# A change to a kernel

A Trainium2 kernel in raw Bass. Each change is traced through the code before it is run; then its result is given, and at the end why.

## The inputs

From the reference program:

~~~python
kernel_name = 'mk_gnn_preln_d2_gnn_r64_27f813'
~~~

The reference program's inputs, by name, type and shape:

~~~text
x: float32 [256, 1024]
src: int32 [8448]
dst: int32 [8448]
edge_weight: float32 [8448]
L0_gnn_W_hh: float32 [2048, 1024]
L0_gnn_b_hh: float32 [1024]
L0_gnn_W_oo: float32 [2048, 1024]
L0_gnn_b_oo: float32 [1024]
L0_gnn_W_ho: float32 [2048, 1024]
L0_gnn_b_ho: float32 [1024]
L0_gnn_W_a: float32 [1024, 1]
L0_gnn_b_a: float32 [1]
L0_gnn_W_hn: float32 [2048, 1024]
L0_gnn_b_hn: float32 [1024]
L0_gnn_W_on: float32 [2048, 1024]
L0_gnn_b_on: float32 [1024]
L1_gnn_bias: float32 [1024]
~~~

## The kernel

This version passes the check below.

~~~python
import concourse.bass as bass
from concourse import mybir
from contextlib import ExitStack
P = 128
N = 256
NT = N // P
D = 1024
KC = D // P
HALF = 512
E = 8448
ET = E // P
NH = 64
GT = 6
OO_TILES = 5
HO0 = 1 + OO_TILES
HO_TILES = ET - HO0
PAIRS = HO_TILES // (2 * GT)
UNITS = 10
WSLOTS = 4
STEP = WSLOTS
RING = 3
SLOTS = 2 * GT
NEG = -3.0e38
EPS = 1e-5
CAST = 1056
def gnn_block(nc, x, edge_ids, dst_row, edge_w, weights, bias_rows, b_oo, w_a, b_a, l1_bias, out):
    f32, f32r, bf16, i32 = mybir.dt.float32, mybir.dt.float32r, mybir.dt.bfloat16, mybir.dt.int32
    ALU = mybir.AluOpType
    ACT = mybir.ActivationFunctionType
    AX = mybir.AxisListType
    h_rows = nc.dram_tensor("h_rows", (N, D), f32, kind="Internal").ap()
    p_ho = nc.dram_tensor("p_ho", (N, D), f32, kind="Internal").ap()
    q_ho = nc.dram_tensor("q_ho", (N, D), f32, kind="Internal").ap()
    p_oo = nc.dram_tensor("p_oo", (N, D), f32, kind="Internal").ap()
    q_oo = nc.dram_tensor("q_oo", (N, D), f32, kind="Internal").ap()
    by_tile = lambda t: t.rearrange("(a p) d -> p a d", p=P)
    ctx = ExitStack()
    with ctx:
        sb = lambda name, shape, dt: ctx.enter_context(nc.sbuf_tensor(name, shape, dt))
        pb = lambda name, shape, dt: ctx.enter_context(nc.psum_tensor(name, shape, dt))
        sem = lambda name: ctx.enter_context(nc.semaphore(name))
        def shared(*makes):
            with ExitStack() as part:
                return [part.enter_context(nc.sbuf_tensor(*m)) for m in makes]
        _, hsh, hsl = shared(("t_low", [P, 2, NT, D], f32), ("hsh", [P, 2, KC, P], f32r),
                             ("hsl", [P, 2, KC, P], f32r))
        T = sb("T", [P, 4, NT, D], f32)
        AT, Wd, h2, h2T, x1 = shared(("AT", [P, NT, N], f32), ("Wd", [P, NT, N], f32), ("h2", [P, NT, N], f32),
                                     ("h2T", [P, NT, N], f32), ("x1", [P, NT, D], f32))
        W = sb("W", [P, WSLOTS, D], f32)
        Wh = sb("Wh", [P, WSLOTS, D], f32r)
        Wl = sb("Wl", [P, WSLOTS, D], f32r)
        hTh = sb("hTh", [P, KC, N], f32r)
        hTl = sb("hTl", [P, KC, N], f32r)
        xs, h = shared(("xs", [P, NT, D], f32), ("h", [P, NT, D], f32))
        G = sb("G", [P, SLOTS, D], f32)
        wa = sb("wa", [P, D], f32)
        brep = sb("brep", [P, D], f32)
        brow = sb("brow", [4, D], f32)
        sel = sb("sel", [4, 4, P], f32)
        ids = sb("ids", [P, ET, 2], i32)
        idf = sb("idf", [P, ET, 2], f32)
        ew = sb("ew", [P, ET], f32)
        ewh = sb("ewh", [P, ET], f32r)
        ewl = sb("ewl", [P, ET], f32r)
        stage_p = sb("stage_p", [P, 2 * GT], i32)
        stage_q = sb("stage_q", [P, 2 * GT], i32)
        stage_h = sb("stage_h", [P, 2], i32)
        dstb = sb("dstb", [P, E], bf16)
        eqT = sb("eqT", [P, 2, NT, GT * P], bf16)
        negm = sb("negm", [P, NT, GT * P], bf16)
        ident = sb("ident", [P, P], f32)
        iota = sb("iota", [P, N], f32)
        pid = sb("pid", [P, NT], f32)
        zero = sb("zero", [P, HALF], bf16)
        bar = sb("bar", [P, 1], f32)
        st = sb("st", [P, NT, 2, 6], f32)
        mv = sb("mv", [P, NT, 2], f32)
        sd = sb("sd", [P, NT], f32)
        rs = sb("rs", [P, NT], f32)
        nb = sb("nb", [P, NT], f32)
        epst = sb("epst", [P, 1], f32)
        lg = sb("lg", [P, 2, GT], f32)
        lg0 = sb("lg0", [P, 1], f32)
        mx = sb("mx", [P, 2, NT], f32)
        mres = sb("mres", [P, 2, NT], f32)
        msp = sb("msp", [P, NT, 3], bf16)
        mg = sb("mg", [P, GT], f32)
        ed = sb("ed", [P, 2, GT + NT], f32)
        ex = sb("ex", [P, 2, GT + NT], f32)
        exh = sb("exh", [P, 2, GT], f32r)
        exl = sb("exl", [P, 2, GT], f32r)
        ohd = sb("ohd", [P, RING, N], f32r)
        ohs = sb("ohs", [P, RING, N], bf16)
        R = sb("R", [P, RING, 4, N], f32r)
        A = sb("A", [P, NT, N], f32)
        den = sb("den", [P, NT], f32)
        psG = pb("psG", [P, 4, HALF], f32)
        psB = pb("psB", [P, 2, HALF], f32)
        psA = pb("psA", [P, NT, N], f32)
        psW = pb("psW", [P, NT, N], f32)
        psM = psB[:, 0, GT // 2 * P:GT // 2 * P + 3 * GT]
        rowsB = psB[:, :, 0:GT // 2 * P]
        s_x, s_ids, s_ew, s_wa, s_small, s_dstb = map(sem, ("x_in", "ids_in", "ew_in", "wa_in", "small_in", "dstb_in"))
        s_w = [sem(f"w_in{i}") for i in range(WSLOTS)]
        s_hi, s_lo, s_wused = sem("w_high_made"), sem("w_low_made"), sem("w_used")
        s_hTl, s_hsTl = sem("hT_low"), sem("hsT_low")
        s_ohs, s_prod = sem("src_onehot"), sem("src_products")
        s_lb = sem("l1_bias_in")
        s_const, s_pool = sem("const_made"), sem("pool_step")
        s_hst, s_hg = sem("h_stored"), [sem("hsrc_in"), sem("hdst_in")]
        s_tab = [sem("p_ho_stored"), sem("q_ho_stored"), sem("p_oo_stored"), sem("q_oo_stored")]
        s_gp = [sem(f"p_rows{i}") for i in range(SLOTS)]
        s_gq = [sem(f"q_rows{i}") for i in range(SLOTS)]
        s_claim = sem("slot_claimed")
        s_used = sem("rows_used")
        s_v, s_a, s_t = sem("vector_step"), sem("scalar_step"), sem("tensor_step")
        s_h, s_hT, s_hTc = sem("h_made"), sem("hT_made"), sem("hT_copied")
        s_hsT, s_hsTc = sem("hsT_made"), sem("hsT_copied")
        s_evac = sem("unit_copied")
        s_hTd, s_ewh = sem("hT_copied_too"), sem("weights_high")
        s_hh = sem("hh_logit")
        s_lg, s_bc, s_m, s_mg = sem("logits_ready"), sem("logit_rows"), sem("max_ready"), sem("edge_max")
        s_ed, s_ex = sem("exp_in"), sem("exp_out")
        s_oh, s_ohu = sem("onehot_ready"), sem("onehot_used")
        s_acc = sem("group_added")
        s_boo = sem("b_oo_added")
        s_AT, s_ATc, s_up = sem("AT_made"), sem("AT_copied"), sem("update_made")
        s_Wd, s_st2, s_sd2, s_nb2, s_h2 = sem("Wd_copied"), sem("var2"), sem("std2"), sem("norm2"), sem("h2_made")
        s_h2T, s_h2Tc, s_y, s_o, s_out = sem("h2T_made"), sem("h2T_copied"), sem("y_made"), sem("out_ready"), sem("out_stored")
        s_var, s_sd, s_nb = sem("var1"), sem("std1"), sem("norm1")
        s_ind = sem("onehotT_ready")
        s_rowsok = sem("rows_claimed")
        block = ctx.enter_context(nc.Block())
        @block.sync
        def _(sp):
            for t in range(NT):
                sp.dma_start(xs[:, t, :], by_tile(x)[:, t, :]).then_inc(s_x, 16)
            sp.dma_start(ids[:, :, :], edge_ids).then_inc(s_ids, 16)
            def load(v, s):
                row = (v * WSLOTS + s) * P
                sp.dma_start(W[:, s, :], weights[bass.ds(row, P), :]).then_inc(s_w[s], 16)
            for s in range(WSLOTS):
                load(0, s)
            sp.dma_start(ew[:, :], edge_w).then_inc(s_ew, 16)
            sp.dma_start(brow[:, :], bias_rows).then_inc(s_small, 16)
            sp.dma_start(bar[:, :], b_a.broadcast_to((P, 1))).then_inc(s_small, 16)
            for s in range(WSLOTS):
                sp.wait_ge(s_lo, s + 1)
                load(1, s)
            sp.dma_start(wa[:, :], w_a.broadcast_to((P, D))).then_inc(s_wa, 16)
            sp.dma_start(brep[:, :], b_oo.broadcast_to((P, D))).then_inc(s_wa, 16)
            with sp.Fori(2, UNITS * KC // WSLOTS) as v:
                for s in range(WSLOTS):
                    sp.wait_ge(s_lo, v * WSLOTS + s + 1 - WSLOTS)
                    load(v, s)
            sp.wait_ge(s_boo, NT)
            sp.dma_start(brep[:, :], l1_bias.broadcast_to((P, D))).then_inc(s_lb, 16)
            sp.wait_ge(s_lo, UNITS * KC)
            sp.dma_start(x1[:, :, :], by_tile(x)).then_inc(s_lb, 16)
            for t in range(NT):
                sp.wait_ge(s_o, t + 1)
                sp.dma_start(by_tile(out)[:, t, :], x1[:, t, :]).then_inc(s_out, 16)
            sp.wait_ge(s_out, 16 * NT)
        @block.gpsimd
        def _(pool):
            nc.gpsimd.memset(ident[:, :], 0.0).then_inc(s_pool, 1)
            nc.gpsimd.memset(sel[:, :, :], 0.0).then_inc(s_pool, 1)
            nc.gpsimd.memset(zero[:, :], 0.0)
            nc.gpsimd.memset(epst[:, :], EPS)
            nc.gpsimd.memset(A[:, :, :], 0.0)
            nc.gpsimd.memset(mx[:, 1, :], NEG)
            nc.gpsimd.iota(iota[:, :], pattern=[[1, N]], base=0, channel_multiplier=0,
                           allow_small_or_imprecise_dtypes=True)
            nc.gpsimd.iota(pid[:, :], pattern=[[P, NT]], base=0, channel_multiplier=1,
                           allow_small_or_imprecise_dtypes=True)
            pool.wait_ge(s_pool, 2)
            nc.gpsimd.affine_select(out=ident[:, :], in_=ident[:, :], compare_op=ALU.not_equal, fill=1.0, base=0,
                                    pattern=[[-1, P]], channel_multiplier=1)
            nc.gpsimd.affine_select(out=sel[:, :, :], in_=sel[:, :, :], compare_op=ALU.not_equal, fill=1.0, base=0,
                                    pattern=[[-1, 4], [0, P]], channel_multiplier=1).then_inc(s_const, 1)
            pool.wait_ge(s_ids, 16)
            nc.gpsimd.tensor_copy(stage_h[:, :], ids[:, 0, :])
            nc.gpsimd.tensor_copy(stage_p[:, :], ids[:, HO0:HO0 + 2 * GT, 0])
            nc.gpsimd.tensor_copy(stage_q[:, :], ids[:, HO0:HO0 + 2 * GT, 1])
            nc.gpsimd.tensor_copy(idf[:, :, :], ids[:, :, :]).then_inc(s_pool, 1)
            pool.wait_ge(s_pool, 3)
            pool.wait_ge(s_hst, 16)
            for c in range(2):
                nc.gpsimd.indirect_dma_start(out=G[:, SLOTS - 2 + c, :], out_offset=None, in_=h_rows,
                                             in_offset=bass.IndirectOffsetOnAxis(ap=stage_h[:, c:c + 1], axis=0)
                                             ).then_inc(s_hg[c], 16)
            for c in range(E // CAST):
                pool.dma_start(dstb[:, c * CAST:(c + 1) * CAST],
                               dst_row[:, c * CAST:(c + 1) * CAST].broadcast_to((P, CAST))).then_inc(s_dstb, 16)
            def p_rows(slot, table):
                nc.gpsimd.indirect_dma_start(out=G[:, slot, :], out_offset=None, in_=table,
                                             in_offset=bass.IndirectOffsetOnAxis(ap=stage_p[:, slot:slot + 1], axis=0)
                                             ).then_inc(s_gp[slot], 16)
            def q_rows(lap, slot, table):
                pool.wait_ge(s_gp[slot], 16 * (lap + 1))
                pool.sem_inc(s_claim, 1)
                nc.gpsimd.indirect_dma_start(out=G[:, slot, :], out_offset=None, in_=table,
                                             in_offset=bass.IndirectOffsetOnAxis(ap=stage_q[:, slot:slot + 1], axis=0),
                                             compute_op=ALU.add).then_inc(s_gq[slot], 16)
            LAG = 3
            def pair(i, first, last):
                n0 = SLOTS * i
                for j in range(SLOTS):
                    if not first:
                        pool.wait_ge(s_used, n0 + j + 1 - SLOTS)
                        pool.sem_inc(s_claim, 1)
                    elif j == 0:
                        pool.wait_ge(s_tab[0], 16)
                        pool.wait_ge(s_hT, 4)
                    elif j == SLOTS - 2:
                        pool.wait_ge(s_hsT, 4)
                    p_rows(j, p_ho)
                    if j == LAG - 1 and not first:
                        for k in range(SLOTS):
                            pool.wait_ge(s_gq[k], 16 * i)
                        pool.sem_inc(s_claim, 1)
                        nc.gpsimd.tensor_copy(stage_q[:, :], ids[:, bass.ds(HO0 + n0, SLOTS), 1]
                                              ).then_inc(s_pool, 1)
                        pool.wait_ge(s_pool, 3 + 2 * i)
                        pool.sem_inc(s_claim, 1)
                    if j >= LAG:
                        if first and j == LAG:
                            pool.wait_ge(s_tab[1], 16)
                        q_rows(i, j - LAG, q_ho)
                for k in range(SLOTS - LAG, SLOTS):
                    q_rows(i, k, q_ho)
                if not last:
                    nc.gpsimd.tensor_copy(stage_p[:, :], ids[:, bass.ds(HO0 + n0 + SLOTS, SLOTS), 0]
                                          ).then_inc(s_pool, 1)
                    pool.wait_ge(s_pool, 4 + 2 * i)
                    pool.sem_inc(s_claim, 1)
            pair(0, True, False)
            with pool.Fori(1, PAIRS - 1) as i:
                pair(i, False, False)
            pair(PAIRS - 1, False, True)
            nc.gpsimd.tensor_copy(stage_p[:, 0:OO_TILES], ids[:, 1:HO0, 0]).then_inc(s_pool, 1)
            for k in range(SLOTS):
                pool.wait_ge(s_gq[k], 16 * PAIRS)
            nc.gpsimd.tensor_copy(stage_q[:, 0:OO_TILES], ids[:, 1:HO0, 1]).then_inc(s_pool, 1)
            pool.wait_ge(s_pool, 3 + 2 * (PAIRS - 1) + 2)
            pool.wait_ge(s_tab[2], 16)
            pool.wait_ge(s_tab[3], 16)
            for j in range(OO_TILES):
                pool.wait_ge(s_used, HO_TILES + j + 1 - SLOTS)
                p_rows(j, p_oo)
            for j in range(OO_TILES):
                q_rows(PAIRS, j, q_oo)
        @block.scalar
        def _(act):
            steps = [0]
            def done(ins):
                steps[0] += 1
                ins.then_inc(s_a, 1)
                act.wait_ge(s_a, steps[0])
            act.wait_ge(s_var, NT)
            act.wait_ge(s_const, 1)
            nc.scalar.activation(sd[:, :], mv[:, :, 1], ACT.Sqrt, bias=epst[:, 0:1]).then_inc(s_sd, 1)
            for t in range(NT):
                act.wait_ge(s_nb, 1)
                nc.scalar.activation(h[:, t, :], xs[:, t, :], ACT.Relu, bias=nb[:, t:t + 1],
                                     scale=rs[:, t:t + 1]).then_inc(s_h, 1)
            act.wait_ge(s_h, NT)
            act.dma_start(by_tile(h_rows), h[:, :, :]).then_inc(s_hst, 16)
            def high(q, slot, lap, first=False):
                act.wait_ge(s_w[slot], 16 * (lap + 1))
                if not first:
                    act.wait_ge(s_wused, q - WSLOTS + 1)
                nc.scalar.copy(Wh[:, slot, :], W[:, slot, :]).then_inc(s_hi, 1)
            def highs(q0, q1):
                for q in range(q0, q1):
                    high(q, q % WSLOTS, q // WSLOTS, first=q < WSLOTS)
            def evac(u, banks):
                act.wait_ge(s_wused, KC * (u + 1))
                for dst, src in banks:
                    nc.scalar.copy(dst, src).then_inc(s_evac, 1)
            def banks_to(tile):
                return [(tile[:, b // 2, b % 2 * HALF:(b % 2 + 1) * HALF], psG[:, b, :]) for b in range(4)]
            highs(0, 2)
            for b in range(4):
                act.wait_ge(s_hT, b + 1)
                nc.scalar.copy(hTh[:, 2 * b:2 * b + 2, :], psG[:, b, :].rearrange("p (k n) -> p k n", n=N)
                               ).then_inc(s_hTc, 1)
            highs(2, 4)
            act.wait_ge(s_ew, 16)
            nc.scalar.copy(ewh[:, :], ew[:, :]).then_inc(s_ewh, 1)
            highs(4, KC + 3)
            evac(0, banks_to(T[:, 0, :, :]))
            act.wait_ge(s_evac, 4)
            act.dma_start(by_tile(p_ho), T[:, 0, :, :]).then_inc(s_tab[0], 16)
            for r in range(4):
                act.wait_ge(s_hsT, r + 1)
                nc.scalar.copy(hsh[:, r // 2, 4 * (r % 2):4 * (r % 2) + 4, :],
                               psB[:, r % 2, :].rearrange("p (k e) -> p k e", e=P)).then_inc(s_hsTc, 1)
            highs(KC + 3, 2 * KC + 3)
            evac(1, banks_to(T[:, 1, :, :]))
            act.wait_ge(s_evac, 8)
            act.dma_start(by_tile(q_ho), T[:, 1, :, :]).then_inc(s_tab[1], 16)
            highs(2 * KC + 3, 4 * KC)
            def exps(g, par):
                act.wait_ge(s_ed, g + 1)
                nc.scalar.activation(ex[:, par, :], ed[:, par, :], ACT.Exp).then_inc(s_ex, 1)
            def products(g, par, tile0, k0, k1, parts=(0, 1, 2, 3)):
                for k in range(k0, k1):
                    act.wait_ge(s_ohs, g * GT + k + 1)
                    col = bass.ds(tile0 + k, 1)
                    for q in parts:
                        val = (exh[:, par, k:k + 1], exl[:, par, k:k + 1], ewh[:, col], ewl[:, col])[q]
                        last = nc.scalar.activation(R[:, k % RING, q, :], ohs[:, k % RING, :], ACT.Copy,
                                                    scale=val.bitcast(f32))
                    last.then_inc(s_prod, 1)
            def step(g, par, tile0):
                q0, lap = 4 * KC + (g + 1) * STEP, g + 2 * STEP + 1
                products(g, par, tile0, 0, 3)
                high(q0, 0, lap)
                products(g, par, tile0, 3, 4)
                high(q0 + 1, 1, lap)
                products(g, par, tile0, 4, 5)
                exps(g + 1, 1 - par)
                products(g, par, tile0, 5, GT)
                high(q0 + 2, 2, lap)
                high(q0 + 3, 3, lap)
            highs(4 * KC, 4 * KC + STEP)
            exps(0, 0)
            step(0, 0, HO0)
            step(1, 1, HO0 + GT)
            act.wait_ge(s_tab[0], 16)
            act.wait_ge(s_tab[1], 16)
            evac(4, banks_to(T[:, 0, :, :]))
            with act.Fori(1, PAIRS - 1) as j:
                for r in range(2):
                    step(2 * j + r, r, HO0 + (2 * j + r) * GT)
                act.wait_ge(s_wused, KC * (j + 5))
                for b in range(4):
                    nc.scalar.copy(T[:, bass.ds(j, 1), b // 2, b % 2 * HALF:(b % 2 + 1) * HALF].rearrange("p a d -> p (a d)"),
                                   psG[:, b, :]).then_inc(s_evac, 1)
            act.dma_start(by_tile(p_oo), T[:, 0, :, :]).then_inc(s_tab[2], 16)
            act.wait_ge(s_boo, NT)
            act.dma_start(by_tile(q_oo), T[:, 1, :, :]).then_inc(s_tab[3], 16)
            g = 2 * PAIRS - 2
            products(g, 0, HO0 + g * GT, 0, 3)
            highs(8 * KC + STEP, 8 * KC + 6)
            products(g, 0, HO0 + g * GT, 3, 5)
            exps(g + 1, 1)
            products(g, 0, HO0 + g * GT, 5, GT)
            highs(8 * KC + 6, 9 * KC)
            act.wait_ge(s_tab[2], 16)
            evac(8, [(T[0:NH, 0, 0, b * HALF:(b + 1) * HALF], psG[0:NH, b, :]) for b in range(2)])
            highs(9 * KC, 9 * KC + STEP)
            g += 1
            products(g, 1, HO0 + g * GT, 0, 3)
            highs(9 * KC + STEP, 9 * KC + 6)
            products(g, 1, HO0 + g * GT, 3, 5)
            exps(g + 1, 0)
            products(g, 1, HO0 + g * GT, 5, GT)
            highs(9 * KC + 6, 10 * KC)
            evac(9, [(T[NH:P, 0, 0, b * HALF:(b + 1) * HALF], psG[NH:P, b, :]) for b in range(2)]
                 + banks_to(T[:, 0, :, :])[2:])
            products(g + 1, 0, 0, 0, GT, parts=(2, 3))
            for j in range(NT):
                act.wait_ge(s_AT, j + 1)
                nc.scalar.copy(AT[:, j, :], psB[:, j, 0:N]).then_inc(s_ATc, 1)
            act.wait_ge(s_ohu, GT * (2 * PAIRS + 1))
            nc.scalar.copy(Wd[:, :, :], psW[:, :, :]).then_inc(s_Wd, 1)
            for t in range(NT):
                act.wait_ge(s_st2, t + 1)
                nc.scalar.activation(sd[:, t:t + 1], mv[:, t, 1:2], ACT.Sqrt, bias=epst[:, 0:1]).then_inc(s_sd2, 1)
                act.wait_ge(s_nb2, t + 1)
                nc.scalar.activation(h2[:, t, :], x1[:, t, 0:N], ACT.Relu, bias=nb[:, t:t + 1],
                                     scale=rs[:, t:t + 1]).then_inc(s_h2, 1)
            for t in range(NT):
                act.wait_ge(s_h2T, t + 1)
                nc.scalar.copy(h2T[:, :, t * P:(t + 1) * P], psB[:, t, 0:N].rearrange("p (j n) -> p j n", n=P)
                               ).then_inc(s_h2Tc, 1)
        @block.vector
        def _(dve):
            steps = [0]
            def chain(ins):
                steps[0] += 1
                ins.then_inc(s_v, 1)
                dve.wait_ge(s_v, steps[0])
            def norm(rows, t, var_sem):
                for b in range(2):
                    chain(nc.vector.bn_stats(st[:, t, b, :], rows[:, t, b * HALF:(b + 1) * HALF]))
                nc.vector.bn_aggr(mv[:, t, :], st[:, t, :, :].rearrange("p b s -> p (b s)")).then_inc(var_sem, 1)
            for t in range(NT):
                dve.wait_ge(s_x, 16 * NT)
                norm(xs, t, s_var)
            dve.wait_ge(s_sd, 1)
            chain(nc.vector.reciprocal(rs[:, :], sd[:, :]))
            nc.vector.scalar_tensor_tensor(out=nb[:, :], in0=mv[:, :, 0], scalar=-1.0, in1=rs[:, :],
                                           op0=ALU.mult, op1=ALU.mult).then_inc(s_nb, 1)
            def low(q, slot):
                dve.wait_ge(s_hi, q + 1)
                nc.vector.tensor_tensor(Wl[:, slot, :], W[:, slot, :], Wh[:, slot, :].bitcast(f32), ALU.subtract
                                        ).then_inc(s_lo, 1)
            def lows(q0, q1):
                for q in range(q0, q1):
                    low(q, q % WSLOTS)
            for b in range(4):
                dve.wait_ge(s_hTc, b + 1)
                nc.vector.tensor_tensor(hTl[:, 2 * b:2 * b + 2, :], psG[:, b, :].rearrange("p (k n) -> p k n", n=N),
                                        hTh[:, 2 * b:2 * b + 2, :].bitcast(f32), ALU.subtract).then_inc(s_hTl, 1)
            lows(0, KC + 2)
            for r in range(4):
                dve.wait_ge(s_hsTc, r + 1)
                nc.vector.tensor_tensor(hsl[:, r // 2, 4 * (r % 2):4 * (r % 2) + 4, :],
                                        psB[:, r % 2, :].rearrange("p (k e) -> p k e", e=P),
                                        hsh[:, r // 2, 4 * (r % 2):4 * (r % 2) + 4, :].bitcast(f32), ALU.subtract
                                        ).then_inc(s_hsTl, 1)
            dve.wait_ge(s_ewh, 1)
            chain(nc.vector.tensor_tensor(ewl[:, :], ew[:, :], ewh[:, :].bitcast(f32), ALU.subtract))
            lows(KC + 2, 2 * KC)
            dve.wait_ge(s_wa, 32)
            dve.wait_ge(s_small, 32)
            dve.wait_ge(s_const, 1)
            dve.wait_ge(s_pool, 3)
            dve.wait_ge(s_dstb, E // CAST * 16)
            CH = 13
            def rows(lap, par, k0, k1):
                for k in range(k0, k1):
                    slot = par * GT + k
                    dve.wait_ge(s_gq[slot], 16 * (lap + 1))
                    nc.vector.scalar_tensor_tensor(out=G[:, slot, :], in0=G[:, slot, :], scalar=0.0, in1=wa[:, :],
                                                   op0=ALU.max, op1=ALU.mult, accum_out=lg[:, par, k:k + 1]
                                                   ).then_inc(s_used, 1)
            def logits(g, par, n_used):
                dve.wait_ge(s_used, n_used)
                nc.vector.tensor_scalar(lg[:, par, :], lg[:, par, :], bar[:, 0:1], None, ALU.add).then_inc(s_lg, 1)
            def post1(g, par, base, tile0):
                for c in range(NT):
                    dve_in = dstb[:, bass.ds(tile0 * P, GT * P)]
                    nc.vector.tensor_scalar(eqT[:, par, c, :], dve_in, pid[:, c:c + 1], None, ALU.is_equal
                                            ).then_inc(s_ind, 1)
                    nc.vector.tensor_scalar(negm[:, c, :], dve_in, pid[:, c:c + 1], NEG, ALU.not_equal, ALU.mult
                                            ).then_inc(s_v, 1)
                dve.wait_ge(s_v, base + 2)
                dve.wait_ge(s_bc, g + 1)
                dve.sem_inc(s_rowsok, 1)
                for c in range(NT):
                    nc.vector.tensor_tensor_reduce(
                        out=negm[:, c, :].rearrange("p (a e) -> p a e", a=2), in0=rowsB,
                        in1=negm[:, c, :].rearrange("p (a e) -> p a e", a=2), scale=1.0,
                        scalar=mx[:, 1 - par, c:c + 1], op0=ALU.add, op1=ALU.max,
                        accum_out=mx[:, par, c:c + 1]).then_inc(s_v, 1)
                dve.wait_ge(s_v, base + 4)
                nc.vector.tensor_tensor(ed[:, par, GT:GT + NT], mx[:, 1 - par, :], mx[:, par, :], ALU.subtract
                                        ).then_inc(s_v, 1)
                nc.vector.tensor_copy(msp[:, :, 0], mx[:, par, :]).then_inc(s_v, 1)
                dve.wait_ge(s_v, base + 6)
                nc.vector.tensor_tensor(mres[:, 0, :], mx[:, par, :], msp[:, :, 0], ALU.subtract).then_inc(s_v, 1)
                dve.wait_ge(s_v, base + 7)
                nc.vector.tensor_copy(msp[:, :, 1], mres[:, 0, :]).then_inc(s_v, 1)
                dve.wait_ge(s_v, base + 8)
                nc.vector.tensor_tensor(mres[:, 1, :], mres[:, 0, :], msp[:, :, 1], ALU.subtract).then_inc(s_v, 1)
                dve.wait_ge(s_v, base + 9)
                nc.vector.tensor_copy(msp[:, :, 2], mres[:, 1, :]).then_inc(s_m, 1)
            def post2(g, par, base):
                dve.wait_ge(s_mg, g + 1)
                nc.vector.tensor_reduce(mg[:, :], psM.rearrange("p (t s) -> p t s", s=3), AX.X, ALU.add
                                        ).then_inc(s_v, 1)
                dve.wait_ge(s_v, base + 10)
                nc.vector.tensor_tensor(ed[:, par, 0:GT], lg[:, par, :], mg[:, :], ALU.subtract).then_inc(s_ed, 1)
            def post3(g, par, base):
                dve.wait_ge(s_ex, g + 1)
                nc.vector.tensor_copy(exh[:, par, :], ex[:, par, 0:GT]).then_inc(s_v, 1)
                dve.wait_ge(s_v, base + 11)
                nc.vector.tensor_tensor(exl[:, par, :], ex[:, par, 0:GT], exh[:, par, :].bitcast(f32), ALU.subtract
                                        ).then_inc(s_v, 1)
                dve.wait_ge(s_v, base + 12)
            def onehot(g, tile0, k, par=0, first=False, parts=()):
                r = k % RING
                if not (first and k < RING):
                    dve.wait_ge(s_ohu, g * GT + k + 1 - RING)
                col = bass.ds(tile0 + k, 1)
                nc.vector.tensor_scalar(ohs[:, r, :], iota[:, :], idf[:, col, 0], None, ALU.is_equal
                                        ).then_inc(s_ohs, 1)
                for q in parts:
                    val = (exh[:, par, k:k + 1], exl[:, par, k:k + 1])[q]
                    nc.vector.tensor_scalar(R[:, r, q, :], iota[:, :], idf[:, col, 0], val.bitcast(f32),
                                            ALU.is_equal, ALU.mult)
                nc.vector.tensor_scalar(ohd[:, r, :], iota[:, :], idf[:, col, 1], None, ALU.is_equal
                                        ).then_inc(s_oh, 1)
            def add(g, par, first=False):
                dve.wait_ge(s_ohu, GT * (g + 1))
                if not first:
                    dve.wait_ge(s_acc, g)
                for c in range(NT):
                    last = nc.vector.scalar_tensor_tensor(out=A[:, c, :], in0=A[:, c, :],
                                                          scalar=ex[:, par, GT + c:GT + c + 1], in1=psA[:, c, :],
                                                          op0=ALU.mult, op1=ALU.add)
                last.then_inc(s_acc, 1)
            base0 = steps[0]
            def vbase(g):
                return base0 + g * (CH - 1)
            def step(g, par, row, chunks, tile0_next=None, first=False, second=False):
                tile0 = HO0 + g * GT
                nxt, at = 1 - par, vbase(g + 1)
                def lowered(n):
                    for q, slot in chunks[n]:
                        low(q, slot)
                lowered(0)
                row(0)
                if not first:
                    add(g - 1, nxt, second)
                onehot(g, tile0, 0, first=first)
                post1(g + 1, nxt, at, tile0 + GT if tile0_next is None else tile0_next)
                onehot(g, tile0, 1, first=first)
                onehot(g, tile0, 2, first=first)
                lowered(1)
                row(1)
                onehot(g, tile0, 3)
                row(2)
                post2(g + 1, nxt, at)
                onehot(g, tile0, 4)
                row(3)
                onehot(g, tile0, 5)
                lowered(2)
                row(4)
                post3(g + 1, nxt, at)
                lowered(3)
                row(5)
            def loop_step(g, j, par, **more):
                step(g, par, lambda k: rows(j + 1, par, k, k + 1),
                     [[(4 * KC + g * STEP + s, s)] for s in range(STEP)], **more)
                logits(g + 2, par, (g + 3) * GT)
            for k in range(GT):
                lows(2 * KC + 3 * k, min(2 * KC + 3 * k + 3, 4 * KC))
                rows(0, 0, k, k + 1)
            logits(0, 0, GT)
            dve.wait_ge(s_wused, KC * 4)
            nc.vector.scalar_tensor_tensor(out=psG[:, 0:2, :].rearrange("p b d -> p (b d)"),
                                           in0=psG[:, 0:2, :].rearrange("p b d -> p (b d)"), scalar=0.0,
                                           in1=wa[:, :], op0=ALU.max, op1=ALU.mult,
                                           accum_out=lg0[:, 0:1]).then_inc(s_hh, 1)
            for k in range(2):
                rows(0, 1, k, k + 1)
            post1(0, 0, vbase(0), HO0)
            for k in range(2, 4):
                rows(0, 1, k, k + 1)
            post2(0, 0, vbase(0))
            for k in range(4, GT):
                rows(0, 1, k, k + 1)
            logits(1, 1, 2 * GT)
            post3(0, 0, vbase(0))
            loop_step(0, 0, 0, first=True)
            loop_step(1, 0, 1, second=True)
            with dve.Fori(1, PAIRS - 1) as j:
                loop_step(2 * j, j, 0)
                loop_step(2 * j + 1, j, 1)
            pieces = lambda q: [[(q + 2 * n + m, (2 * n + m) % WSLOTS) for m in range(2)] for n in range(STEP)]
            dve.wait_ge(s_evac, 8 + 4 * 2)
            for t in range(NT):
                nc.vector.tensor_tensor(T[:, 1, t, :], T[:, 1, t, :], brep[:, :], ALU.add).then_inc(s_boo, 1)
            pieces = lambda q: [[(q + 2 * n + m, (2 * n + m) % WSLOTS) for m in range(2)] for n in range(STEP)]
            g = 2 * PAIRS - 2
            def last_rows(k):
                if k == 0:
                    nc.vector.tensor_copy(lg[:, 0, 0:1], lg0[:, :]).then_inc(s_used, 1)
                    return
                dve.wait_ge(s_gq[k - 1], 16 * (PAIRS + 1))
                nc.vector.scalar_tensor_tensor(out=G[:, k - 1, :], in0=G[:, k - 1, :], scalar=0.0, in1=wa[:, :],
                                               op0=ALU.max, op1=ALU.mult, accum_out=lg[:, 0, k:k + 1]
                                               ).then_inc(s_used, 1)
            step(g, 0, last_rows, pieces(8 * KC))
            logits(g + 2, 0, HO_TILES + GT)
            step(g + 1, 1, lambda k: None, pieces(9 * KC), tile0_next=0)
            add(g + 1, 1)
            g = 2 * PAIRS
            for k in range(GT):
                onehot(g, 0, k, parts=(0, 1))
            add(g, 0)
            steps[0] = vbase(g + 1)
            dve.wait_ge(s_acc, g + 1)
            dve.wait_ge(s_acc, g + 1)
            chain(nc.vector.tensor_reduce(den[:, :], A[:, :, :], AX.X, ALU.add))
            chain(nc.vector.tensor_scalar(den[:, :], den[:, :], 0.5, None, ALU.max))
            chain(nc.vector.reciprocal(den[:, :], den[:, :]))
            dve.wait_ge(s_evac, 8 + 4 * 4 + 6)
            dve.wait_ge(s_lb, 32)
            for t in range(NT):
                dve.wait_ge(s_up, t + 1)
                prod = psG[:, 2 * t:2 * t + 2, :].rearrange("p b d -> p (b d)")
                chain(nc.vector.scalar_tensor_tensor(out=G[:, t, :], in0=prod, scalar=den[:, t:t + 1],
                                                     in1=T[:, 0, t, :], op0=ALU.mult, op1=ALU.add))
                chain(nc.vector.scalar_tensor_tensor(out=x1[:, t, :], in0=G[:, t, :], scalar=0.0, in1=x1[:, t, :],
                                                     op0=ALU.max, op1=ALU.add))
                norm(x1, t, s_st2)
            for t in range(NT):
                dve.wait_ge(s_sd2, t + 1)
                chain(nc.vector.reciprocal(rs[:, t:t + 1], sd[:, t:t + 1]))
                nc.vector.scalar_tensor_tensor(out=nb[:, t:t + 1], in0=mv[:, t, 0:1], scalar=-1.0,
                                               in1=rs[:, t:t + 1], op0=ALU.mult, op1=ALU.mult).then_inc(s_nb2, 1)
            for t in range(NT):
                dve.wait_ge(s_h2, t + 1)
                chain(nc.vector.tensor_tensor(x1[:, t, :], x1[:, t, :], brep[:, :], ALU.add))
            for t in range(NT):
                dve.wait_ge(s_y, t + 1)
                nc.vector.tensor_tensor(x1[:, t, 0:N], x1[:, t, 0:N], (psA, psW)[t][:, 0, :], ALU.add).then_inc(s_o, 1)
        @block.tensor
        def _(pe):
            pe.wait_ge(s_const, 1)
            pe.wait_ge(s_h, NT)
            for b in range(4):
                for q in range(4):
                    k, t = 2 * b + q // 2, q % 2
                    last = nc.tensor.transpose(psG[:, b, q * P:(q + 1) * P], h[:, t, k * P:(k + 1) * P], ident[:, :])
                last.then_inc(s_hT, 1)
            nc.tensor.matmul(psW[:, :, :].rearrange("p c n -> p (c n)"), zero[:, 0:P], zero[:, :],
                             start=True, stop=False, skip_group_check=True)
            pe.wait_ge(s_hTl, 4)
            def chunk(q, k, tiles, opened=False, last=True):
                pe.wait_ge(s_lo, q + 1)
                s = k % WSLOTS
                for high, low, bank in tiles:
                    passes = ((high, Wh), (high, Wl), (low, Wh))
                    for n, (lhs, rhs) in enumerate(passes):
                        for half in range(2):
                            ins = nc.tensor.matmul(psG[:, bank + half, :], lhs(k), rhs[:, s, half * HALF:(half + 1) * HALF],
                                                   start=not opened and k == 0 and n == 0,
                                                   stop=last and k == KC - 1 and n == 2)
                ins.then_inc(s_wused, 1)
            def bias(row, tiles):
                for _, _, bank in tiles:
                    for half in range(2):
                        nc.tensor.matmul(psG[:, bank + half, :], sel[:, row, :],
                                         brow[:, half * HALF:(half + 1) * HALF], start=True, stop=False)
            nodes = [(lambda k, t=t: hTh[:, k, t * P:(t + 1) * P], lambda k, t=t: hTl[:, k, t * P:(t + 1) * P], 2 * t)
                     for t in range(NT)]
            for k in range(KC):
                chunk(k, k, nodes)
            for r in range(4):
                if r % 2 == 0:
                    pe.wait_ge(s_hg[r // 2], 16)
                if r >= 2:
                    pe.wait_ge(s_hsTl, r - 1)
                for q in range(4):
                    k = 4 * (r % 2) + q
                    last = nc.tensor.transpose(psB[:, r % 2, q * P:(q + 1) * P], G[:, SLOTS - 2 + r // 2, k * P:(k + 1) * P],
                                               ident[:, :])
                last.then_inc(s_hsT, 1)
            pe.wait_ge(s_small, 32)
            pe.wait_ge(s_evac, 4)
            bias(0, nodes)
            for k in range(KC):
                chunk(KC + k, k, nodes, opened=True)
            pe.wait_ge(s_hsTl, 4)
            pe.wait_ge(s_evac, 8)
            for c in range(2):
                ends = [(lambda k, c=c: hsh[:, c, k, :], lambda k, c=c: hsl[:, c, k, :], 0)]
                if c == 0:
                    bias(1, ends)
                for k in range(KC):
                    chunk((2 + c) * KC + k, k, ends, opened=True, last=c == 1)
            def spread(g, par):
                pe.wait_ge(s_lg, g + 1)
                for k in range(GT):
                    a, q = divmod(k, GT // 2)
                    last = nc.tensor.matmul(psB[:, a, q * P:(q + 1) * P],
                                            lg[:, par, k:k + 1].broadcast_to((P, P)), ident[:, :],
                                            start=True, stop=True)
                last.then_inc(s_bc, 1)
            def edge_max(g, par):
                pe.wait_ge(s_ind, (g + 1) * 2)
                pe.wait_ge(s_m, g + 1)
                for k in range(GT):
                    for c in range(NT):
                        last = nc.tensor.matmul(psM[:, 3 * k:3 * k + 3], eqT[:, par, c, k * P:(k + 1) * P],
                                                msp[:, c, :], start=c == 0, stop=c == NT - 1)
                last.then_inc(s_mg, 1)
            def sums(g, k0, k1, first=False):
                if k0 == 0:
                    if not first:
                        pe.wait_ge(s_acc, g)
                    nc.tensor.matmul(psA[:, :, :].rearrange("p c n -> p (c n)"), zero[:, 0:P], zero[:, :],
                                     start=True, stop=False, skip_group_check=True)
                for k in range(k0, k1):
                    pe.wait_ge(s_oh, g * GT + k + 1)
                    pe.wait_ge(s_prod, g * GT + k + 1)
                    for c in range(NT):
                        for q in range(4):
                            ins = nc.tensor.matmul((psA if q < 2 else psW)[:, c, :],
                                                   ohd[:, k % RING, c * P:(c + 1) * P], R[:, k % RING, q, :],
                                                   start=False, stop=False, skip_group_check=True)
                    ins.then_inc(s_ohu, 1)
            def step(g, par, q, k0, tiles=nodes, per=1, opened=False, first=False):
                def chunks(n):
                    for m in range(per * n, per * (n + 1)):
                        chunk(q + m, k0 + m, tiles, opened=opened)
                spread(g + 1, 1 - par)
                chunks(0)
                sums(g, 0, 3, first)
                edge_max(g + 1, 1 - par)
                chunks(1)
                sums(g, 3, GT)
                chunks(2)
                chunks(3)
            spread(0, 0)
            edge_max(0, 0)
            pe.wait_ge(s_hh, 1)
            step(0, 0, 4 * KC, 0, first=True)
            step(1, 1, 4 * KC + STEP, STEP)
            with pe.Fori(1, PAIRS - 1) as j:
                pe.wait_ge(s_evac, 8 + 4 * j)
                step(2 * j, 0, 4 * KC + 2 * j * STEP, 0)
                step(2 * j + 1, 1, 4 * KC + (2 * j + 1) * STEP, STEP)
            g = 2 * PAIRS - 2
            pe.wait_ge(s_evac, 8 + 4 * 4)
            bias(2, nodes[:1])
            step(g, 0, 8 * KC, 0, tiles=nodes[:1], per=2, opened=True)
            pe.wait_ge(s_evac, 8 + 4 * 4 + 2)
            bias(3, nodes)
            step(g + 1, 1, 9 * KC, 0, per=2, opened=True)
            sums(g + 2, 0, GT)
            pe.wait_ge(s_acc, 2 * PAIRS + 1)
            for j in range(NT):
                for c in range(NT):
                    last = nc.tensor.transpose(psB[:, j, c * P:(c + 1) * P], A[:, c, j * P:(j + 1) * P], ident[:, :])
                last.then_inc(s_AT, 1)
            pe.wait_ge(s_ATc, NT)
            pe.wait_ge(s_evac, 8 + 4 * 4 + 6)
            for rows, bank, v, cols in ((slice(0, NH), 0, 2, slice(0, NH)), (slice(NH, P), 0, 3, slice(NH, P)),
                                        (slice(0, P), 2, 3, slice(P, N))):
                for half in range(2):
                    for j in range(NT):
                        last = nc.tensor.matmul(psG[rows, bank + half, :], AT[:, j, cols],
                                                T[:, v, j, half * HALF:(half + 1) * HALF],
                                                start=j == 0, stop=j == NT - 1)
                if rows.stop == P:
                    last.then_inc(s_up, 1)
            for t in range(NT):
                pe.wait_ge(s_h2, t + 1)
                for j in range(NT):
                    last = nc.tensor.transpose(psB[:, t, j * P:(j + 1) * P], h2[:, t, j * P:(j + 1) * P], ident[:, :])
                last.then_inc(s_h2T, 1)
            pe.wait_ge(s_Wd, 1)
            for t in range(NT):
                pe.wait_ge(s_h2Tc, t + 1)
                for j in range(NT):
                    last = nc.tensor.matmul((psA, psW)[t][:, 0, :], h2T[:, j, t * P:(t + 1) * P], Wd[:, j, :],
                                            start=j == 0, stop=j == NT - 1)
                last.then_inc(s_y, 1)
def kernel(**inputs):
    import numpy as np
    import concourse.bacc as bacc
    from concourse.bass_utils import run_bass_kernel_spmd
    a = {k: np.asarray(v) for k, v in inputs.items()}
    D_ = 1024
    top = lambda w: a[f"L0_gnn_W_{w}"][:D_]
    bot = lambda w: a[f"L0_gnn_W_{w}"][D_:]
    cols = lambda v: v.reshape(-1, 128).T
    arrays = {
        "x": a["x"],
        "edge_ids": np.ascontiguousarray(np.stack([cols(a["src"]), cols(a["dst"])], axis=2)),
        "dst_row": np.ascontiguousarray(a["dst"].reshape(1, -1)),
        "edge_w": np.ascontiguousarray(cols(a["edge_weight"])),
        "weights": np.ascontiguousarray(np.concatenate(
            [top("ho"), bot("ho"), top("hh"), bot("hh"), top("oo"), bot("oo"), bot("hn"), bot("on"),
             top("hn"), top("on")])),
        "bias_rows": np.ascontiguousarray(np.stack([a[f"L0_gnn_b_{w}"] for w in ("ho", "hh", "hn", "on")])),
        "b_oo": a["L0_gnn_b_oo"].reshape(1, -1),
        "w_a": np.ascontiguousarray(a["L0_gnn_W_a"].reshape(1, -1)),
        "b_a": a["L0_gnn_b_a"].reshape(1, 1),
        "l1_bias": a["L1_gnn_bias"].reshape(1, -1),
    }
    nc = bacc.Bacc("TRN2", target_bir_lowering=False, num_devices=1)
    aps = [nc.dram_tensor(k, v.shape, mybir.dt.from_np(v.dtype), kind="ExternalInput").ap() for k, v in arrays.items()]
    out = nc.dram_tensor("out", a["x"].shape, mybir.dt.float32, kind="ExternalOutput").ap()
    gnn_block(nc, *aps, out)
    return run_bass_kernel_spmd(nc, [arrays], core_ids=[0]).results[0]["out"]
~~~

## The check

Each version is built for the chip and then run in the instruction-level simulator with its race detector on. The run must end, and the outputs must be finite and agree with the reference within bounds. A version can fail by a data race, a semaphore race, a deadlock, NaN or inf, wrong values, a read of memory that it has not written, or a refusal by the build. The simulator fills memory that was never written with NaN and refuses most reads of bytes that still belong to an earlier tile. The race detector takes semaphore waits and drains, with what follows from them, as order. Queue order serves between TensorE's matmuls and transposes, except in the row-tile case below; on another engine it does not order a compute instruction's write after an earlier compute instruction's read, whatever the distance. It also counts as data races, when nothing orders them, two engines on one PSUM bank and 32-partition quadrant, reads included; two matmuls from different row tiles of one tiling mode into one bank and quadrant; and two Pool instructions in which different Q7 cores both read or both write the same 16 partitions, the cores being counted from each operand's start partition. A wait on an engine's compute instruction covers its earlier compute instructions. Most reads of SBUF or PSUM bytes last written under another tensor's name are refused, padding included.

## Change 1, to the kernel above

~~~diff
--- before.py
+++ after.py
@@ -315,17 +315,17 @@
                                                     scale=val.bitcast(f32))
                     last.then_inc(s_prod, 1)
             def step(g, par, tile0):
-                q0, lap = 4 * KC + (g + 1) * STEP, g + 2 * STEP + 1
+                q0, lap = 4 * KC + g * STEP, g + 2 * STEP
                 products(g, par, tile0, 0, 3)
-                high(q0, 0, lap)
+                high(q0 + 2, 2, lap)
                 products(g, par, tile0, 3, 4)
-                high(q0 + 1, 1, lap)
+                high(q0 + 3, 3, lap)
                 products(g, par, tile0, 4, 5)
                 exps(g + 1, 1 - par)
+                high(q0 + STEP, 0, lap + 1)
                 products(g, par, tile0, 5, GT)
-                high(q0 + 2, 2, lap)
-                high(q0 + 3, 3, lap)
-            highs(4 * KC, 4 * KC + STEP)
+                high(q0 + STEP + 1, 1, lap + 1)
+            highs(4 * KC, 4 * KC + 2)
             exps(0, 0)
             step(0, 0, HO0)
             step(1, 1, HO0 + GT)
@@ -344,18 +344,21 @@
             act.dma_start(by_tile(q_oo), T[:, 1, :, :]).then_inc(s_tab[3], 16)
             g = 2 * PAIRS - 2
             products(g, 0, HO0 + g * GT, 0, 3)
-            highs(8 * KC + STEP, 8 * KC + 6)
-            products(g, 0, HO0 + g * GT, 3, 5)
+            highs(8 * KC + 2, 8 * KC + 4)
+            products(g, 0, HO0 + g * GT, 3, 4)
+            highs(8 * KC + 4, 8 * KC + 6)
+            products(g, 0, HO0 + g * GT, 4, 5)
             exps(g + 1, 1)
             products(g, 0, HO0 + g * GT, 5, GT)
-            highs(8 * KC + 6, 9 * KC)
+            highs(8 * KC + 6, 9 * KC + 2)
             act.wait_ge(s_tab[2], 16)
             evac(8, [(T[0:NH, 0, 0, b * HALF:(b + 1) * HALF], psG[0:NH, b, :]) for b in range(2)])
-            highs(9 * KC, 9 * KC + STEP)
             g += 1
             products(g, 1, HO0 + g * GT, 0, 3)
-            highs(9 * KC + STEP, 9 * KC + 6)
-            products(g, 1, HO0 + g * GT, 3, 5)
+            highs(9 * KC + 2, 9 * KC + 4)
+            products(g, 1, HO0 + g * GT, 3, 4)
+            highs(9 * KC + 4, 9 * KC + 6)
+            products(g, 1, HO0 + g * GT, 4, 5)
             exps(g + 1, 0)
             products(g, 1, HO0 + g * GT, 5, GT)
             highs(9 * KC + 6, 10 * KC)
@@ -688,11 +691,15 @@
                                                    ohd[:, k % RING, c * P:(c + 1) * P], R[:, k % RING, q, :],
                                                    start=False, stop=False, skip_group_check=True)
                     ins.then_inc(s_ohu, 1)
-            def step(g, par, q, k0, tiles=nodes, per=1, opened=False, first=False):
+            def step(g, par, q, k0, tiles=nodes, per=1, row=None, copied=None, first=False):
                 def chunks(n):
                     for m in range(per * n, per * (n + 1)):
-                        chunk(q + m, k0 + m, tiles, opened=opened)
+                        chunk(q + m, k0 + m, tiles, opened=row is not None)
                 spread(g + 1, 1 - par)
+                if copied is not None:
+                    pe.wait_ge(s_evac, copied)
+                if row is not None:
+                    bias(row, tiles)
                 chunks(0)
                 sums(g, 0, 3, first)
                 edge_max(g + 1, 1 - par)
@@ -706,16 +713,11 @@
             step(0, 0, 4 * KC, 0, first=True)
             step(1, 1, 4 * KC + STEP, STEP)
             with pe.Fori(1, PAIRS - 1) as j:
-                pe.wait_ge(s_evac, 8 + 4 * j)
-                step(2 * j, 0, 4 * KC + 2 * j * STEP, 0)
+                step(2 * j, 0, 4 * KC + 2 * j * STEP, 0, copied=8 + 4 * j)
                 step(2 * j + 1, 1, 4 * KC + (2 * j + 1) * STEP, STEP)
             g = 2 * PAIRS - 2
-            pe.wait_ge(s_evac, 8 + 4 * 4)
-            bias(2, nodes[:1])
-            step(g, 0, 8 * KC, 0, tiles=nodes[:1], per=2, opened=True)
-            pe.wait_ge(s_evac, 8 + 4 * 4 + 2)
-            bias(3, nodes)
-            step(g + 1, 1, 9 * KC, 0, per=2, opened=True)
+            step(g, 0, 8 * KC, 0, tiles=nodes[:1], per=2, row=2, copied=8 + 4 * 4)
+            step(g + 1, 1, 9 * KC, 0, per=2, row=3, copied=8 + 4 * 4 + 2)
             sums(g + 2, 0, GT)
             pe.wait_ge(s_acc, 2 * PAIRS + 1)
             for j in range(NT):
~~~

### Trace

1. Hunks in order.
- ScalarE `step`: `q0, lap` move back by one STEP. The four `high` calls now cover q0+2, q0+3, q0+4 and q0+5, in slots 2, 3, 0, 1, and one of them sits between `exps` and the last product. The prologue shrinks to `highs(32, 34)`. Touched: Wh, s_hi, s_w, s_wused.
- ScalarE tail: highs ranges 66-67, 68-69, 70-73, then 74-75, 76-77, 78-79. `highs(9*KC, 9*KC+STEP)` after evac(8) is gone.
- TensorE `step`: new `row` and `copied`. The `s_evac` wait and the bias matmuls follow `spread`.
- TensorE callers: the separate waits and biases are removed. Touched: psB, psG, s_evac.

2. Constants: ET=66, HO0=6, HO_TILES=60, PAIRS=5, KC=8, WSLOTS=STEP=4. Steps g=0..7 use chunks 32+4g to 35+4g, and steps 8 and 9 use 64-71 and 72-79.

3. Is every chunk made high once, in order, with the right lap? The prologue makes 32, 33. Step g makes 34+4g, 35+4g with lap g+8, and (34+4g)//4 = g+8. It then makes 36+4g, 37+4g with lap g+9, and 36//4 = 9 for g=0. Step 7 ends at 65. The tail goes on with 66,67 | 68,69 | 70..73 | 74,75 | 76,77 | 78,79. That totals 80, so s_hi ends at 80, and `low(q)` waiting `s_hi, q + 1` still names its own chunk.

4. Are Wh, Wl and W reused safely? `high` keeps `act.wait_ge(s_wused, q - WSLOTS + 1)`, so chunk q-4 has been multiplied before Wh is overwritten. That chunk waited on `s_lo`, so low(q-4) has read Wh as well. `low(q)` follows s_hi, hence follows chunk q-4 for Wl. The load of q waits for s_lo ≥ q-3, so low(q-4) has finished with W. Each s_w count has one load outstanding, since that low stands behind the ScalarE wait for the previous lap. None of these guards was altered.

5. Deadlock at g=0? ScalarE: exps(0), products 0-2, high(34) needing s_wused 31, product 3, high(35) needing 32. VectorE waits s_wused ≥ 32 before step 0, so both are met. VectorE: low(32) needs s_hi 33 and low(33) needs 34, both from the prologue. high(36) needs s_wused 33, which is chunk 32. TensorE issues chunk 32 right after spread(1), and spread needs s_lg 2 from `logits(1, 1, ...)`, before VectorE's step 0. high(37) needs chunk 33, which comes after edge_max(1). edge_max waits for s_m 2 from post1, and low(33) follows onehot 2. Product 5 precedes high(37), so sums(0,3,6) is not starved.

6. Could `high(q0 + STEP, 0, lap + 1)` before product 5 hold up what it needs? At general g it needs chunk 32+4g and the load that waits s_lo ≥ 33+4g. low(32+4g) opens VectorE's step and its high was made in step g-1. TensorE's chunk is ahead of sums(g,0,3). Nothing there needs product 5.

7. Middle trip j=2, g=4 and 5: `copied=16`. s_evac is 4 and 8 from evac(0) and evac(1), 12 from evac(4), and 16 after the j=1 body. ScalarE issued the j=1 copies before step 4, so chunk 48 proceeds and high(52), needing s_wused 49, can pass. At g=5, high(56) needs chunk 52 and high(57) needs 53. The copies then need s_wused 56, chunk 55. low(55) uses high(55), made after product 3 of g=5, and post3 needs exps(6), already issued. No cycle.

8. Step g=8. VectorE: 64,65 | 66,67 | 68,69 | 70,71.
- Highs 66,67 need s_wused 63,64, the end of step 7, and come after product 2. VectorE's low 66,67 follow onehot 2 and precede onehot 3, which product 3 needs.
- Highs 68,69 need chunks 64,65. TensorE's wait is 24, and the j=3 body brings s_evac to 24.
- Highs 70,71 need chunks 66,67, which follow edge_max(9).
- Highs 72,73 need chunks 68,69, after sums(8,3,6). Product 5 is already issued, and low(68), low(69) need only highs 68,69. The loads of 72,73 wait s_lo 69,70, the same lows.

9. evac(8) waits s_wused 72. low(71) needs high(71), made earlier. s_evac becomes 26.

10. Step g=9: chunk 72 waits `copied=26`, and VectorE's opening lows use highs 72,73, which precede evac(8). Highs 74,75 need 71,72. Highs 76,77 need chunks 72,73. Highs 78,79 need chunks 74,75, after edge_max(10), which depends on post1(10) and on psA sums fed by products 0-2. evac(9) waits 80. s_evac ends at 30 = 8+16+6, matching the later waits.

11. Does spread ahead of the s_evac wait race? It reads lg and ident and writes psB. ScalarE's pending copies read psG and write T, which are other banks and buffers. The earlier psB readers are post1 and post2 on VectorE. logits(g+1) is issued after them, but queue order on VectorE alone would not order a write after reads. Here TensorE waits on s_lg, and a wait on an engine's compute instruction covers its earlier compute instructions. Closed by `pe.wait_ge(s_lg, g + 1)` inside spread.

12. Did another engine inherit order from the old evac-before-spread? VectorE touches T[:,1] only after `dve.wait_ge(s_evac, 8 + 4 * 2)`, and T[:,0] after s_evac 30. Its psG uses have s_hTl/s_hh/s_up order. No inherited edge is missing.

13. psG writes: `bias(row, tiles)` is after the wait and before chunks(0). For row=2, banks 0,1 are opened with start=True, and `opened=row is not None` stops chunk k=0 from starting again. For row=3 banks 0..3 are opened after evac(8) read banks 0,1. Banks 2,3 were last read before s_evac 24. The Trainium skill's PSUM page says a start clears bits over its whole bank and quadrants; each half here is its own bank, and spread's starts are in psB, so no open sum is cleared. With `row=None`, chunk 0 starts as before.

14. exh, exl and R: post3(g+1) waits for exps(g+1), which follows products of g-1 on ScalarE, the last readers of that parity. R slots stay guarded by s_ohu through s_ohs. Moving `high` changes neither.

15. Build: g is a loop expression, `lap + 1` and `q0 + STEP` are plain sums, slots are constants, and `copied=8 + 4 * j` goes to the same wait as before. No new tensor, operand shape or name is introduced.

16. The riskiest spots are high(36+4g) ahead of product 5, closed by chunks(0) standing before `sums(g, 0, 3, first)`, and the spread moved before the evac wait, closed by its own s_lg wait and separate banks. Counts, laps and guards all agree, so the forecast is a clean run with unchanged values.

Verdict before the run: it passes the check (chance of passing: 93 in 100).

### Result

The version passed the check.

## Why change 1 passed

A near version failed with a data race:

~~~text
RaceCondition: Single-core race (core 0)
READ(Wh) without proper synchronization with prior op WRITE(Wh) which is Activation instruction #82, but this READ is only synchronized with Activation instructions through #81.
Prior Instruction I-851 : ACT TensorCopy wait:S[w_used]>=32 out=[dt.float32r@Wh_set+3072:[[4096, 128], [1, 1024]]] in=[dt.float32@W_set+3072:[[4096, 128], [1, 1024]]]  update:S[w_high_made]++1
Current Instruction I-1579 : DVE TensorTensor wait:S[w_high_made]>=36 out=[dt.float32r@Wl_set+3072:[[4096, 128], [1, 1024]]] in=[dt.float32@W_set+3072:[[4096, 128], [1, 1024]], dt.float32@Wh_set+3072:[[4096, 128], [1, 1024]]] op=AluOpType.subtract  update:S[w_low_made]++1
~~~

From that version to this one:

~~~diff
--- before.py
+++ after.py
@@ -320,8 +320,8 @@
                 high(q0 + 2, 2, lap)
                 products(g, par, tile0, 3, 4)
-                high(q0 + STEP, 0, lap + 1)
+                high(q0 + 3, 3, lap)
                 products(g, par, tile0, 4, 5)
                 exps(g + 1, 1 - par)
-                high(q0 + 3, 3, lap)
+                high(q0 + STEP, 0, lap + 1)
                 products(g, par, tile0, 5, GT)
                 high(q0 + STEP + 1, 1, lap + 1)
~~~

`s_hi` is one counter shared by all chunks and all four slots. `dve.wait_ge(s_hi, q + 1)` in `low` shows that chunk q is copied only if ScalarE issues the `high` calls in rising chunk order. The change redistributes those calls, so their order is the easiest thing to break. In this version step 0 makes chunks 34, 35, 36, 37 after `highs(4 * KC, 4 * KC + 2)` has made 32 and 33. The 36th increment therefore belongs to chunk 35, because `high(q0 + 3, 3, lap)` stands before `high(q0 + STEP, 0, lap + 1)`.

The near version had those two calls swapped. Chunk 36 raised `s_hi` to 36 while chunk 35 was not yet copied. The message names that pair: I-851, the write of `Wh` at +3072 (slot 3) waiting `w_used` >= 32, which is chunk 35, and I-1579, which reads those bytes after waiting `w_high_made` >= 36. Order reached only Activation instruction #81, likely `exps(1)`, which `post3` waits for through `s_ex`.

The deciding rule comes from the code's count and the message together: a count of one engine's increments does not prove what that engine issues after the counted one.

The slot guard `act.wait_ge(s_wused, q - WSLOTS + 1)` is unchanged, and `chunks(0)` precedes `sums(g, 0, 3, first)`, so `high(q0 + STEP, 0, lap + 1)` ahead of product 5 closes no cycle.

The trace in hindsight. Step 3 decided it: it lists 34+4g, 35+4g, 36+4g and 37+4g, then the tail to 79, and ties that order to `low(q)`. Recounted, `s_hi` ends at 80 with each count on its own chunk. Step 16 named the place of high(36+4g) ahead of product 5 and the moved spread as the riskiest spots; the near run shows that the order between chunks 35 and 36 was a nearer one, which step 3 had already closed. The pass settles the deadlock questions of steps 5 to 10 and the spread question of step 11 in the simulator. Behaviour on a chip is not run.

To carry over. When producer calls that share one counting semaphore are moved, list the new issue order and check that the n-th increment still belongs to the item whose consumer waits for n; here a swap of two slots' copies was enough for a race.
